# Splitting the relation-message accumulation between VectorE and a ScalarE-to-GpSimd path with a two-slot staging buffer

A Trainium2 kernel in raw Bass, reviewed for correctness before it was run.

## The reference

~~~python
import numpy as np
import jax
import jax.numpy as jnp
def _softmax(x, axis=-1):
    return jax.nn.softmax(x, axis=axis)
def _gelu(x):
    return jax.nn.gelu(x, approximate=True)
def _silu(x):
    return jax.nn.silu(x)
def _sigmoid(x):
    return jax.nn.sigmoid(x)
def _layernorm(x, axis=-1, eps=1e-05):
    m = jnp.mean(x, axis=axis, keepdims=True)
    v = jnp.var(x, axis=axis, keepdims=True)
    return (x - m) / jnp.sqrt(v + eps)
def _scatter_add(tgt, idx, src, axis=0):
    return tgt.at[idx].add(src)
def _segment_sum(src, seg, n):
    return jax.ops.segment_sum(src, seg, n)
kernel_name = 'mk_gnn_resnorm_d4_gnn_r8_03eb74'
def setup_inputs(seed: int=0):
    np.random.seed(seed)
    _w = jnp.asarray
    def _rec_inputs():
        import jax
        import jax.numpy as jnp
        _gk = jax.random.key(seed)
        x = -0.0003019 + 1 * jax.random.normal(jax.random.fold_in(_gk, 1), (1250, 1024), jnp.float32)
        _s = jax.random.randint(jax.random.fold_in(_gk, 2), (10000,), 0, 1250, jnp.int32)
        _d = jax.random.randint(jax.random.fold_in(_gk, 3), (10000,), 0, 1250, jnp.int32)
        _loop = jnp.arange(1250, dtype=jnp.int32)
        src = jnp.concatenate([_s, _d, _loop])
        dst = jnp.concatenate([_d, _s, _loop])
        _o = jnp.argsort(dst, stable=True)
        src = src[_o]
        dst = dst[_o]
        edge_type_8 = jax.random.randint(jax.random.fold_in(_gk, 13), (21250,), 0, 8, jnp.int32)
        return (x, src, dst, edge_type_8)
    x, src, dst, edge_type_8 = _rec_inputs()
    def _L0_gnn_setup():
        import jax, jax.numpy as jnp
        import numpy as np
        N = 2500
        E = 40000
        D_IN = 1024
        D_OUT = 1024
        key = jax.random.key(seed)
        k1, k2, k3, k4 = jax.random.split(key, 4)
        x = jax.random.normal(k1, (N, D_IN), dtype=jnp.float32)
        edge_index = jax.random.randint(k2, (2, E), 0, N, dtype=jnp.int64)
        W = jax.random.normal(k3, (D_OUT, D_IN), dtype=jnp.float32) * (1.0 / np.sqrt(D_IN))
        b = jax.random.normal(k4, (D_OUT,), dtype=jnp.float32) * 0.01
        return {'x': x, 'edge_index': edge_index, 'W': W, 'b': b}
    _L0_gnn_all = _L0_gnn_setup()
    _L0_gnn_in = {k: v for k, v in _L0_gnn_all.items() if k in ('W', 'b')}
    del _L0_gnn_all
    def _L1_gnn_setup():
        import jax, jax.numpy as jnp
        import numpy as np
        N_NODES = 3125
        N_EDGES = 50000
        D = 1024
        def _sage_layer(h, edge_src, edge_dst, deg_inv, W_self, W_neigh, b):
            msg = h[edge_src]
            agg = jax.ops.segment_sum(msg, edge_dst, num_segments=h.shape[0])
            mean = agg * deg_inv[:, None]
            return h @ W_self + mean @ W_neigh + b
        key = jax.random.key(seed)
        ks = jax.random.split(key, 8)
        s = 1.0 / np.sqrt(D)
        return {'x': jax.random.normal(ks[0], (N_NODES, D), dtype=jnp.float32), 'edge_src': jax.random.randint(ks[1], (N_EDGES,), 0, N_NODES, dtype=jnp.int32), 'edge_dst': jax.random.randint(ks[2], (N_EDGES,), 0, N_NODES, dtype=jnp.int32), 'W_self0': jax.random.normal(ks[3], (D, D), dtype=jnp.float32) * s, 'W_neigh0': jax.random.normal(ks[4], (D, D), dtype=jnp.float32) * s, 'b0': jnp.zeros((D,), dtype=jnp.float32), 'W_self1': jax.random.normal(ks[5], (D, D), dtype=jnp.float32) * s, 'W_neigh1': jax.random.normal(ks[6], (D, D), dtype=jnp.float32) * s, 'b1': jnp.zeros((D,), dtype=jnp.float32)}
    _L1_gnn_all = _L1_gnn_setup()
    _L1_gnn_in = {k: v for k, v in _L1_gnn_all.items() if k in ('W_self0', 'W_neigh0', 'b0', 'W_self1', 'W_neigh1', 'b1')}
    del _L1_gnn_all
    def _L2_gnn_setup():
        import jax, jax.numpy as jnp
        import numpy as np
        N = 2500
        E = 40000
        IN = 1024
        HID = 256
        H = 4
        D = HID // H
        OUT = 1024
        EPS = 1e-06
        NEG_SLOPE = 0.2
        key = jax.random.key(seed)
        ks = jax.random.split(key, 8)
        x = jax.random.normal(ks[0], (N, IN), dtype=jnp.float32)
        edge_index = jax.random.randint(ks[1], (2, E), 0, N, dtype=jnp.int64)
        s = 0.02
        return {'x': x, 'edge_index': edge_index, 'rms_w': jnp.ones((IN,), dtype=jnp.float32), 'W_down': jax.random.normal(ks[2], (IN, HID), dtype=jnp.float32) * s, 'Wl': jax.random.normal(ks[3], (HID, HID), dtype=jnp.float32) * s, 'Wr': jax.random.normal(ks[4], (HID, HID), dtype=jnp.float32) * s, 'att': jax.random.normal(ks[5], (H, D), dtype=jnp.float32) * s, 'W_up': jax.random.normal(ks[6], (HID, OUT), dtype=jnp.float32) * s}
    _L2_gnn_all = _L2_gnn_setup()
    _L2_gnn_in = {k: v for k, v in _L2_gnn_all.items() if k in ('rms_w', 'W_down', 'Wl', 'Wr', 'att', 'W_up')}
    del _L2_gnn_all
    def _L3_gnn_setup():
        import jax, jax.numpy as jnp
        import numpy as np
        N, D, R, E = (1250, 1024, 8, 10000)
        def _rgcn(x, edge_index, edge_type, weight, root, bias):
            src, dst = (edge_index[0], edge_index[1])
            msgs = x[src]
            out = x @ root + bias
            n = x.shape[0]
            for r in range(weight.shape[0]):
                mask = (edge_type == r).astype(x.dtype)
                sums = jax.ops.segment_sum(msgs * mask[:, None], dst, num_segments=n)
                cnt = jax.ops.segment_sum(mask, dst, num_segments=n)
                mean = sums / jnp.maximum(cnt, 1.0)[:, None]
                out = out + mean @ weight[r]
            return out
        key = jax.random.key(seed)
        ks = jax.random.split(key, 8)
        s = 1.0 / np.sqrt(D)
        x = jax.random.normal(ks[0], (N, D), dtype=jnp.float32)
        edge_index = jax.random.randint(ks[1], (2, E), 0, N, dtype=jnp.int64)
        edge_type = jax.random.randint(ks[2], (E,), 0, R, dtype=jnp.int64)
        weight = jax.random.normal(ks[3], (R, D, D), dtype=jnp.float32) * s
        root = jax.random.normal(ks[4], (D, D), dtype=jnp.float32) * s
        bias = jnp.zeros((D,), dtype=jnp.float32)
        w_gate = jax.random.normal(ks[5], (2 * D, D), dtype=jnp.float32) * (1.0 / np.sqrt(2 * D))
        b_gate = jnp.zeros((D,), dtype=jnp.float32)
        return {'x': x, 'edge_index': edge_index, 'edge_type': edge_type, 'weight': weight, 'root': root, 'bias': bias, 'w_gate': w_gate, 'b_gate': b_gate}
    _L3_gnn_all = _L3_gnn_setup()
    _L3_gnn_in = {k: v for k, v in _L3_gnn_all.items() if k in ('weight', 'root', 'bias', 'w_gate', 'b_gate')}
    del _L3_gnn_all
    return {'x': x, 'src': src, 'dst': dst, 'edge_type_8': edge_type_8, 'L0_gnn_W': _L0_gnn_in['W'], 'L0_gnn_b': _L0_gnn_in['b'], 'L1_gnn_W_self0': _L1_gnn_in['W_self0'], 'L1_gnn_W_neigh0': _L1_gnn_in['W_neigh0'], 'L1_gnn_b0': _L1_gnn_in['b0'], 'L1_gnn_W_self1': _L1_gnn_in['W_self1'], 'L1_gnn_W_neigh1': _L1_gnn_in['W_neigh1'], 'L1_gnn_b1': _L1_gnn_in['b1'], 'L2_gnn_rms_w': _L2_gnn_in['rms_w'], 'L2_gnn_W_down': _L2_gnn_in['W_down'], 'L2_gnn_Wl': _L2_gnn_in['Wl'], 'L2_gnn_Wr': _L2_gnn_in['Wr'], 'L2_gnn_att': _L2_gnn_in['att'], 'L2_gnn_W_up': _L2_gnn_in['W_up'], 'L3_gnn_weight': _L3_gnn_in['weight'], 'L3_gnn_root': _L3_gnn_in['root'], 'L3_gnn_bias': _L3_gnn_in['bias'], 'L3_gnn_w_gate': _L3_gnn_in['w_gate'], 'L3_gnn_b_gate': _L3_gnn_in['b_gate']}
def reference(x, src, dst, edge_type_8, L0_gnn_W, L0_gnn_b, L1_gnn_W_self0, L1_gnn_W_neigh0, L1_gnn_b0, L1_gnn_W_self1, L1_gnn_W_neigh1, L1_gnn_b1, L2_gnn_rms_w, L2_gnn_W_down, L2_gnn_Wl, L2_gnn_Wr, L2_gnn_att, L2_gnn_W_up, L3_gnn_weight, L3_gnn_root, L3_gnn_bias, L3_gnn_w_gate, L3_gnn_b_gate):
    import jax
    import jax.numpy as jnp
    def _L0_gnn_ref(x, edge_index, W, b):
        import jax, jax.numpy as jnp
        import numpy as np
        N = 2500
        E = 40000
        D_IN = 1024
        D_OUT = 1024
        num_nodes = x.shape[0]
        self_idx = jnp.arange(num_nodes, dtype=edge_index.dtype)
        ei = jnp.concatenate([edge_index, jnp.stack([self_idx, self_idx], axis=0)], axis=1)
        row, col = (ei[0], ei[1])
        h = jnp.einsum('nd,od->no', x, W) + b
        deg = jnp.zeros((num_nodes,), dtype=h.dtype).at[row].add(1.0)
        deg_inv_sqrt = deg ** (-0.5)
        norm = deg_inv_sqrt[row] * deg_inv_sqrt[col]
        msg = norm[:, None] * h[col]
        out = jax.ops.segment_sum(msg, row, num_segments=num_nodes)
        return out
    def _L1_gnn_ref(x, edge_src, edge_dst, W_self0, W_neigh0, b0, W_self1, W_neigh1, b1):
        import jax, jax.numpy as jnp
        import numpy as np
        N_NODES = 3125
        N_EDGES = 50000
        D = 1024
        def _sage_layer(h, edge_src, edge_dst, deg_inv, W_self, W_neigh, b):
            msg = h[edge_src]
            agg = jax.ops.segment_sum(msg, edge_dst, num_segments=h.shape[0])
            mean = agg * deg_inv[:, None]
            return h @ W_self + mean @ W_neigh + b
        N = x.shape[0]
        deg = jax.ops.segment_sum(jnp.ones_like(edge_dst, dtype=x.dtype), edge_dst, num_segments=N)
        deg_inv = 1.0 / jnp.maximum(deg, 1.0)
        h = jax.nn.relu(_sage_layer(x, edge_src, edge_dst, deg_inv, W_self0, W_neigh0, b0))
        out = _sage_layer(h, edge_src, edge_dst, deg_inv, W_self1, W_neigh1, b1)
        return out
    def _L2_gnn_ref(x, edge_index, rms_w, W_down, Wl, Wr, att, W_up):
        import jax, jax.numpy as jnp
        import numpy as np
        N = 2500
        E = 40000
        IN = 1024
        HID = 256
        H = 4
        D = HID // H
        OUT = 1024
        EPS = 1e-06
        NEG_SLOPE = 0.2
        n = x.shape[0]
        ms = jnp.mean(jnp.square(x), axis=-1, keepdims=True)
        x = x * jax.lax.rsqrt(ms + EPS) * rms_w
        x = x @ W_down
        loop = jnp.arange(n, dtype=edge_index.dtype)
        src = jnp.concatenate([edge_index[0], loop])
        dst = jnp.concatenate([edge_index[1], loop])
        xl = (x @ Wl).reshape(n, H, D)
        xr = (x @ Wr).reshape(n, H, D)
        msg = xl[src] + xr[dst]
        act = jnp.where(msg > 0, msg, NEG_SLOPE * msg)
        e = jnp.einsum('ehd,hd->eh', act, att)
        m = jax.ops.segment_max(e, dst, num_segments=n)
        p = jnp.exp(e - m[dst])
        denom = jax.ops.segment_sum(p, dst, num_segments=n)
        alpha = p / (denom[dst] + 1e-16)
        out = jax.ops.segment_sum(alpha[..., None] * xl[src], dst, num_segments=n)
        out = out.reshape(n, HID)
        return out @ W_up
    def _L3_gnn_ref(x, edge_index, edge_type, weight, root, bias, w_gate, b_gate):
        import jax, jax.numpy as jnp
        import numpy as np
        N, D, R, E = (1250, 1024, 8, 10000)
        def _rgcn(x, edge_index, edge_type, weight, root, bias):
            src, dst = (edge_index[0], edge_index[1])
            msgs = x[src]
            out = x @ root + bias
            n = x.shape[0]
            for r in range(weight.shape[0]):
                mask = (edge_type == r).astype(x.dtype)
                sums = jax.ops.segment_sum(msgs * mask[:, None], dst, num_segments=n)
                cnt = jax.ops.segment_sum(mask, dst, num_segments=n)
                mean = sums / jnp.maximum(cnt, 1.0)[:, None]
                out = out + mean @ weight[r]
            return out
        u = _rgcn(x, edge_index, edge_type, weight, root, bias)
        z = jnp.concatenate([u, x], axis=1) @ w_gate + b_gate
        h = jnp.tanh(u) * z + x * (1.0 - z)
        return h
    edge_index = jnp.stack([src, dst])
    x = _layernorm(x + _L0_gnn_ref(x, edge_index, L0_gnn_W, L0_gnn_b), axis=-1)
    x = _layernorm(x + _L1_gnn_ref(x, src, dst, L1_gnn_W_self0, L1_gnn_W_neigh0, L1_gnn_b0, L1_gnn_W_self1, L1_gnn_W_neigh1, L1_gnn_b1), axis=-1)
    x = _layernorm(x + _L2_gnn_ref(x, edge_index, L2_gnn_rms_w, L2_gnn_W_down, L2_gnn_Wl, L2_gnn_Wr, L2_gnn_att, L2_gnn_W_up), axis=-1)
    x = _layernorm(x + _L3_gnn_ref(x, edge_index, edge_type_8, L3_gnn_weight, L3_gnn_root, L3_gnn_bias, L3_gnn_w_gate, L3_gnn_b_gate), axis=-1)
    return x
_drawn_inputs = setup_inputs
def setup_inputs(seed=0):
    import zlib
    import numpy as np
    out = dict(_drawn_inputs(seed))
    spreads = {'L1_gnn_b0': (0.0, 0.1),
     'L1_gnn_b1': (0.0, 0.1),
     'L2_gnn_rms_w': (1.0, 0.6),
     'L3_gnn_bias': (0.0, 0.1),
     'L3_gnn_b_gate': (0.0, 0.1)}
    factors = {'L0_gnn_b': 3.615, 'L2_gnn_Wr': 64.0, 'L2_gnn_att': 55.842}
    for name, (base, spread) in spreads.items():
        noise = np.random.default_rng([zlib.crc32(name.encode()), seed]).standard_normal(out[name].shape)
        drawn = base * np.exp(spread * noise) if base else spread * noise
        out[name] = jnp.asarray(drawn.astype(out[name].dtype))
    for name, factor in factors.items():
        out[name] = (out[name] * factor).astype(out[name].dtype)
    return out
~~~

## The kernel before

This version passed the check below.

Parts that the change does not touch are left out, as marked.

~~~python
from contextlib import ExitStack
import concourse.bass as bass
from concourse import mybir
F32 = mybir.dt.float32
F32R = mybir.dt.float32r
F16 = mybir.dt.float16
I32 = mybir.dt.int32
ALU = mybir.AluOpType
ACT = mybir.ActivationFunctionType
AX = mybir.AxisListType
N = 1250
D = 1024
NT = 10
EP = 128
ET = 167
E_LAST = 41
NREL = 8
ROWS = [128] * 9 + [98]
CH = [(0, 418), (418, 416), (834, 416)]
TPAD = 1280
LN_EPS = 1e-5
RMS_EPS = 1e-6
NEG = -3.0e38
XS = 1024.0
WHOLE = 1.5 * 2.0 ** 23
KB = 1024
BASE = 16512
NX, NL, NZ, NB, NPT, LAG = 4, 4, 10, 3, 11, 5
NG, LAST_B = 3, (ET - 1) // NB
ORDER = ([0] * 3 + [1, 0] * 3 + [2, 1, 0] * ET)[:ET]
TURN_D = (8, 9, 2, 3, 4, 5, 6, 7, 0, 1)
NBR = 7
NFR = NBR
YS = 56.0
BH = 2 * NBR
NS, NU = 16, 4
HS = 1024 * YS
NMX = 48
FOLD = [range(4 * n - 4, 4 * n) if 0 < n < 7 else range(24 + 88 * (n - 7) // 10, 24 + 88 * (n - 6) // 10) if 0 < n < 17 else range(0)
        for n in range(20)]
ONE_HOT = [range(0, E_LAST), range(E_LAST, 85), range(85, 129), range(129, ET)]
TALL = [NT] * BH
def behind(t):
    return min(max(int((t - 6) / (4.3 * NB)), 0), LAST_B)
SPLIT_SLAB = [behind(0 if q < NS else 31 + 52 * ((q - NS) // 8) + 3.25 * ((q - NS) % 8 + 1)) for q in range(16 * NBR)]
COUNTED = [range(t, min(t + 14, ET)) for t in range(0, ET, 14)]
GROUPS, GT = 51, 4
TILES = GROUPS * GT
NPAD = TILES * 128
FAR = 1 << 20
SOON = 96
NGB, NUB, NYB, NOH, NZX, NLW = 6, 5, 3, 4, 3, 4
LATE_SET = (0, 0, 0, 0, 1, 0)
AHEAD = 3
BESIDE = [[] for _ in range(GROUPS)]
for n in range(AHEAD, 30):
    BESIDE[44 * (n - AHEAD) // 27].append((3 + n // NT, n % NT))
BEFORE = [(3 + n // NT, n % NT) for n in range(AHEAD)]
LATE_AT = {**{g: 32 + g for g in range(8)}, **{g: 28 + g for g in range(12, 20)}}
GATE_AT = 43
PIECES = [[b] if b < NMX else [] for b in range(LAST_B + 1)]
EARLY_MX = {1: ((1, 0),), 2: ((1, 1), (1, 2)), 3: ((2, 0),), 4: ((2, 1),), 5: ((2, 2),), 6: ((3, 0),), 7: ((3, 1),), 8: ((3, 2),)}
# ... lines 63 to 113 left out
def program(nc, x, xt, src, dst, ety, w0, b0, ws0, wn0, bb0, ws1, wn1, bb1, rmsw, wdown, wl, wr, att, wup, wupt,
            wslab, wroot, bias, wgx, wgu, bgate, out):
    ctx = ExitStack()
    with ctx:
        def at(name, shape, dt, kb):
            return nc.alloc_sbuf_tensor_at(name, shape, dt, offset=BASE + int(kb * KB))
        def dram(name, shape, dt=F32):
            return nc.dram_tensor(name, shape, dt, kind="Internal").ap()
        T0 = [dram(f"T0_{i}", (TPAD, N)) for i in range(3)]
        CT = dram("CT", (128, 80))
        PT = dram("PT", (NPAD, 4), I32)
        GI = dram("GI", (1, GROUPS), I32)
        OH = dram("OH", (GROUPS, 128, GT, 128), F16)
        YD = dram("YD", (NREL * N, D))
        X3 = dram("X3", (N, D))
        ZX = dram("ZX", (N, D))
        EM = dram("EM", (TPAD, N * 4))
        X1 = dram("X1", (N, D))
        X2 = dram("X2", (N, D))
        HD = dram("HD", (N, D))
        ZD = dram("ZD", (N, D))
        BD = dram("BD", (N + 1, N))
        XL = dram("XL", (N, 256))
        XR = dram("XR", (N, 256))
        UD = dram("UD", (NBR, N, D))
        VD = dram("VD", (NBR, 2, 128, D))
        signals = []
        def steps(name):
            s = Signal(ctx.enter_context(nc.semaphore(name)))
            signals.append(s)
            return s
        def landed(name):
            s = Signal(ctx.enter_context(nc.semaphore(name)), 16)
            signals.append(s)
            return s
        P, V, A, G = steps("tensor_done"), steps("vector_done"), steps("scalar_done"), steps("gpsimd_done")
# ... lines 150 to 176 left out
        psum = Banks([ctx.enter_context(nc.psum_tensor(f"ps{i}", [128, 512], F32)) for i in range(8)], P.h)
# ... lines 178 to 207 left out
        O = 19.5
# ... lines 209 to 310 left out
        mx = at("mx", [128, 3, 4], F32, O + 69.5)
        rd = at("rd", [128, 2, 4], F32, O + 69.5625)
        z3 = [at(f"z3{i}", [128, D], F32, O + 4 * i) for i in range(NT)]
        gsh = at("gsh", [128, 2, N], F32R, O + 160.25)
        gsl = at("gsl", [128, 2, N], F32R, O + 170.25)
        vv = [at(f"vv{i}", [128, 2, 2, D], F32R, O + (112, 96)[i]) for i in range(2)]
        uu = [at(f"uu{i}", [128, D], F32, O + 128 + 4 * i) for i in range(NUB)]
        yo = [at(f"yo{i}", [128, D], F32, O + 148 + 4 * i) for i in range(NYB)]
        x3t = at("x3t", [128, 8, 2, N], F16, O + 40)
        lw = [at(f"lw{i}", [128, 512], F32, O + 180.25 + 2 * i) for i in range(NLW)]
        ls = [[at(f"ls{a}{k}", [128, 2, 512], F16, O + 80 + 16 * a + 2 * k) for k in range(8)] for a in range(2)]
        total = at("total", [128, NT * D], F32, O)
        sums = [total[:, 512 * j:NT * D] for j in range(2)]
        which = [at(f"which{i}", [128, GT, 128], F16, 1 + i) for i in range(2)]
        hot = [at(f"hot{i}", [128, GT, 128], F16, O + 160.25 + i) for i in range(NOH)]
        yg = [at(f"yg{i}", [128, D], F32, O + 112 + 4 * i) for i in range(NGB)]
        yp = [at(f"yp{i}", [128, 2, D], F16, O + 136 + 4 * i) for i in range(NGB)]
        zs = [at(f"zs{i}", [128, 512], F32, O + 166 + 2 * i) for i in range(NZX)]
        w1 = at("w1", [128, 8, 2, D], F32R, O + 40)
        uT = [at(f"uT{i}", [128, 2, 8, 128], F32R, O + 104 + 8 * i) for i in range(2)]
        th = [at(f"th{i}", [128, D], F32, O + 120 + 4 * i) for i in range(2)]
        zz = [at(f"zz{i}", [128, D], F32, O + 128 + 4 * i) for i in range(2)]
        on = [at(f"on{i}", [128, D], F32, O + 136 + 4 * i) for i in range(3)]
        xr = [at(f"xr{i}", [128, D], F32, O + 164.25 + 4 * i) for i in range(3)]
        zr = [at(f"zr{i}", [128, D], F32, O + 176.25 + 4 * i) for i in range(3)]
        bgr = at("bgr", [128, D], F32, 7)
        sage_weights = ((wn0, ws0), (wn1, ws1))
        diag = EM.rearrange("a (b h) -> (a b) h", h=4)
        heads = [(i, h) for i in range(NT) for h in range(4)]
        late = [wslab[2 * NBR + h] for h in range(2)] + [wroot[h] for h in range(2)] + [wgx[h] for h in range(2)] + [wgu[h] for h in range(2)]
        def groups_of(k0):
            return list(range(4 * k0, min(4 * k0 + 4, NT)))
        def four(ps, r):
            return ps[:, :].rearrange("p (m c) -> p m c", m=4)[:, :, 0:r]
        def tensor(pe):
            w = Waits(pe)
            psum.start()
# ... lines 348 to 666 left out
            def late_unit(u, i):
                c, r = slice(128 * i, 128 * i + ROWS[i]), ROWS[i]
                ps = psum.take("late", u, i)
                w.wait_ge(*V("x3T", i))
                w.wait_ge(*psum.empty("late", u, i))
                for k in range(8):
                    t = ls[LATE_SET[u]][k]
                    w.wait_ge(*V("late", 8 * u + k))
                    pe.matmul(ps[0:r, :], x3t[:, k, 0, c], t[:, 0, :], start=(k == 0), stop=False)
                    pe.matmul(ps[0:r, :], x3t[:, k, 0, c], t[:, 1, :], start=False, stop=False)
                    ins = pe.matmul(ps[0:r, :], x3t[:, k, 1, c], t[:, 0, :], start=False, stop=(k == 7))
                ins.then_inc(*P.tick("late", u, i))
            def turn_x3(i):
                w.wait_ge(*A("x3", i))
# ... lines 681 to 700 left out
            for g in range(GROUPS):
                for j in range(2):
                    psum.take("sums", g, j)
                w.wait_ge(*oh_in[g % NOH](g))
                for m in range(GT):
                    t = GT * g + m
                    w.wait_ge(*V("yl", t))
                    for h in range(2):
                        for j in range(2):
                            if m == 0 and h == 0:
                                w.wait_ge(*psum.empty("sums", g, j))
                            ins = pe.matmul(psum.at("sums", g, j)[:, :], hot[g % NOH][:, m, :],
                                            yp[t % NGB][:, h, 512 * j:512 * j + 512], start=(m == 0 and h == 0),
                                            stop=(m == GT - 1 and h == 1))
                    ins.then_inc(*P.tick("used", t))
                P.at["sums", g] = P.n
                for u, i in BESIDE[g]:
                    late_unit(u, i)
            def turn_u(i):
                r = ROWS[i]
                w.wait_ge(*V("u"))
                for h in range(2):
                    ps = psum.take("uT", i, h)
                    w.wait_ge(*psum.empty("uT", i, h))
                    turn(ps, [(ps[:, 128 * m:128 * m + r], sums[0][0:r, D * i + 512 * h + 128 * m:D * i + 512 * h + 128 * m + 128],
                               ident[0:r, 0:r]) for m in range(4)]).then_inc(*P.tick("uT", i, h))
            def gate(i):
                r, t = ROWS[i], uT[i % 2]
                w.wait_ge(*V("uT", i))
                for j in range(2):
                    o = slice(512 * j, 512 * j + 512)
                    ps = psum.take("zg", i, j)
                    w.wait_ge(*psum.empty("zg", i, j))
                    for k in range(8):
                        w.wait_ge(*V("late", 48 + 8 * j + k))
                        pe.matmul(ps[0:r, :], t[:, 0, k, 0:r], w1[:, k, 0, o], start=(k == 0), stop=False)
                        pe.matmul(ps[0:r, :], t[:, 0, k, 0:r], w1[:, k, 1, o], start=False, stop=False)
                        ins = pe.matmul(ps[0:r, :], t[:, 1, k, 0:r], w1[:, k, 0, o], start=False, stop=(k == 7))
                    ins.then_inc(*P.tick("zg", i, j))
            turn_u(0)
# ... lines 741 to 766 left out
        def vector(dve):
# ... lines 768 to 813 left out
            def low_fold(q):
# ... lines 815 to 817 left out
                dve.tensor_reduce(out=wmx[:, q:q + 1], in_=rf[q % 6][:, :], axis=AX.X, op=ALU.max,
                                  apply_absolute_value=True).then_inc(*V.tick("sf", q))
            def whole(to, by):
                w.wait_ge(*V.now())
                dve.tensor_scalar(out=to, in0=to, scalar1=1.0 / by, scalar2=None, op0=ALU.mult).then_inc(*V.tick())
                w.wait_ge(*V.now())
                dve.tensor_scalar(out=to, in0=to, scalar1=WHOLE, scalar2=None, op0=ALU.add).then_inc(*V.tick())
                w.wait_ge(*V.now())
                dve.tensor_scalar(out=to, in0=to, scalar1=WHOLE, scalar2=None, op0=ALU.subtract).then_inc(*V.tick())
                w.wait_ge(*V.now())
            def cells():
# ... lines 829 to 1384 left out
            w.wait_ge(*V.now())
            dve.tensor_reduce(out=yscale[:, 0:1], in_=sbw[:, 1, :], axis=AX.X, op=ALU.max).then_inc(*V.tick())
            def largest(j):
                w.wait_ge(*sx_in(j))
# ... lines 1389 to 1417 left out
            def maxima0(h):
                r = ROWS[0]
                w.wait_ge(*em_in[0](0))
                dve.tensor_reduce(out=mx[0:r, 0, h:h + 1], in_=eb[0][0:r, :, h], axis=AX.X, op=ALU.max,
                                  negate=True).then_inc(*V.tick("mx", 0, h))
            def maxima(i, part):
                if not 0 < i < NT:
                    return
# ... lines 1426 to 1518 left out
            def late_scales():
# ... lines 1520 to 1523 left out
                w.wait_ge(*V.now())
                dve.tensor_tensor(yscale[:, 0:1], yscale[:, 0:1], lscale[:, 1, 0:1], ALU.max).then_inc(*V.tick())
                w.wait_ge(*V.now())
                dve.reciprocal(lscale[:, 1, :], lscale[:, 1, :]).then_inc(*V.tick("lscale"))
                dve.reciprocal(yscale[:, 1:2], yscale[:, 0:1]).then_inc(*V.tick())
                w.wait_ge(*recs_in("recs"))
                w.wait_ge(*V.now())
# ... lines 1531 to 1542 left out
            def low_late(q):
                t = ls[LATE_SET[q // 8]][q % 8]
                w.wait_ge(*A("late", q))
                dve.scalar_tensor_tensor(out=t[:, 1, :], in0=lw[q % NLW][:, :], scalar=lscale[:, 1, q // 16:q // 16 + 1],
                                         in1=t[:, 0, :], op0=ALU.mult, op1=ALU.subtract).then_inc(*V.tick("late", q))
            def add_root(u, i):
                r, c = ROWS[i], slice(D * i + 512 * (u - 2), D * i + 512 * (u - 2) + 512)
                w.wait_ge(*P("late", u, i))
                w.wait_ge(*A("sums", i))
                dve.scalar_tensor_tensor(out=sums[0][0:r, c], in0=psum.at("late", u, i)[0:r, :], scalar=lscale[0:r, 0, 1:2],
                                         in1=sums[0][0:r, c], op0=ALU.mult, op1=ALU.add).then_inc(
                    *psum.taken_out(V, "late", u, i))
            for r in range(NBR):
# ... lines 1556 to 1562 left out
                        low_late(8 * (r - 3) + i - 1)
                if r in (1, 2):
                    for i in range(5 * r - 5, 5 * r):
                        turned_rows("x3T", i)
                if r == 5:
                    for i in range(NT):
                        add_root(2, i)
            for u, i in BEFORE:
                add_root(u, i)
            def low_gathered(t):
                a = t % NGB
                w.wait_ge(*A("yh", t))
                dve.scalar_tensor_tensor(out=yp[a][:, 1, :], in0=yg[a][:, :], scalar=recs[:, t, 2:3], in1=yp[a][:, 0, :],
                                         op0=ALU.mult, op1=ALU.subtract).then_inc(*V.tick("yl", t))
            def add_sums(g):
                first = dve.value_load(turns[0:1, g:g + 1], min_val=0, max_val=D * (NT - 1))
                w.wait_ge(*P("sums", g))
                w.wait_ge(*V.now())
                for j in range(2):
                    to = sums[j][:, bass.ds(first, 512)]
                    dve.scalar_tensor_tensor(out=to, in0=psum.at("sums", g, j)[:, :], scalar=yscale[:, 0:1], in1=to,
                                             op0=ALU.mult, op1=ALU.add).then_inc(*psum.taken_out(V, "sums", g, j))
            def low_gate(n):
                q, k, c = 48 + n, n % 8, slice(512 * (n // 8), 512 * (n // 8) + 512)
                w.wait_ge(*A("late", q))
                dve.tensor_tensor(w1[:, k, 1, c], lw[q % NLW][:, :], w1[:, k, 0, c].bitcast(F32), ALU.subtract).then_inc(
                    *V.tick("late", q))
            for i in range(NT):
                w.wait_ge(*A("sums", i))
            for g in range(GROUPS):
                for t in range(GT * g, GT * g + GT):
                    low_gathered(t)
                if g in LATE_AT:
                    low_late(LATE_AT[g])
                if g > 0:
                    add_sums(g - 1)
                    for u, i in BESIDE[g - 1]:
                        if u < 4:
                            add_root(u, i)
                if g >= GATE_AT:
# ... lines 1603 to 1642 left out
        def scalar(act):
# ... lines 1644 to 1687 left out
            for i in range(NT):
                r = ROWS[i]
                for j in range(2):
                    c = slice(512 * j, 512 * j + 512)
                    act.mul(yhi[0:r, i, c], yraw[0:r, i, c], dis[0:r, i:i + 1]).then_inc(*A.tick("yhi", i, j))
            def turned_rows(stage, i, split):
                r = ROWS[i]
                for h in range(2):
# ... lines 1696 to 1698 left out
                    if stage in ("x2T", "x3T"):
                        to = (x16 if stage == "x2T" else x3t)
                        act.mul(to[:, 4 * h:4 * h + 4, 0, 128 * i:128 * i + r], pv, XS).then_inc(*A.tick(stage, i, h))
                    elif split:
                        if stage == "hT":
                            w.wait_ge(*V("ssc", 1))
                        act.mul(xh16[s], pv, XS if stage == "xT" else ssc[:, 1, 2:3]).then_inc(*A.tick(stage, i, h))
                    else:
                        act.activation(xT[s], pv, ACT.Copy).then_inc(*psum.taken_out(A, stage, i, h))
# ... lines 1708 to 1737 left out
            def high_weights(layer, n, q):
                for m in range(2):
# ... lines 1740 to 1751 left out
                    w.wait_ge(*V("ssc", layer))
                    act.mul(wb[n][:, 0, :, 128 * m:128 * m + 128], wp[a][:, :, :], ssc[:, layer, n:n + 1]).then_inc(
                        *A.tick("wb", layer, n, q, m))
                    w_turn[0] += 1
            def split_x1(i):
                if i < 8:
                    s = (slice(None), slice(None), slice(128 * i, 128 * i + 128))
                    w.wait_ge(*A("xT", i))
                    act.mul(xh16[s], xT[s], XS).then_inc(*A.tick("x1s", i))
            def finish_inner(q, i):
                r, n = ROWS[i], NT * q + i
# ... lines 1763 to 1800 left out
            for layer in range(2):
# ... lines 1802 to 1806 left out
                for q in range(4):
# ... lines 1808 to 1821 left out
                    for i in range(NT):
# ... lines 1823 to 1826 left out
                        else:
                            finish_outer(q, i)
                            if (q, i) == (3, 1):
                                w.wait_ge(*V("wd"))
                                act.mul(wds[:, 0, :, :], wd[:, :, :], wdm[:, 3:4]).then_inc(*A.tick("wds"))
                        if i == 3 and q < 3:
                            high_weights(layer, 0, q + 1)
# ... lines 1834 to 1839 left out
            for i in range(NT):
# ... lines 1841 to 1845 left out
                for c, o in {6: ((0, 0), (0, 1), (1, 0), (1, 1)), 9: ((2, 0), (2, 1))}.get(i, ()):
# ... lines 1847 to 1850 left out
                    w.wait_ge(*pt_fill("pt"))
                    act.mul(xd[:, o, c0:c0 + cn], psum.at("xd", c, o)[:, 0:cn], wdm[:, 2:3]).then_inc(
                        *psum.taken_out(A, "xd", c, o))
            A.at["xd",] = A.n
            for s in x2_out:
                s.at["last",] = s.n
            def high_slab(q):
# ... lines 1858 to 1866 left out
                w.wait_ge(*V("sbw"))
                act.mul(sl[q % NS][:, 0, :], sw[q % 6][:, :], sbw[:, 0, q // 16:q // 16 + 1]).then_inc(*A.tick("slab", q))
            w.wait_ge(*P("xd", 2, 1))
            for q in range(4):
# ... lines 1871 to 1891 left out
            def put_u(g, m):
# ... lines 1893 to 1898 left out
                t = psum.taken_out(A, "u", g, m)
                act.mul(ue[a][0:rm, :], psum.at("u", g, m)[0:rm, :], sbw[0:rm, 2, r:r + 1]).then_inc(*t)
                w.wait_ge(*A.now())
                act.dma_start(to, ue[a][0:rm, :]).then_inc(*u_out[a].tick(n))
            def exponentials(i, h):
                r, a, n = ROWS[i], i % 3, (4 * i + h) % 6
# ... lines 1905 to 1965 left out
            def bias_in_sums(i):
                w.wait_ge(*P("x3T", i, 1))
                w.wait_ge(*x3_out[i // 5]("x3"))
                w.wait_ge(*b_in("bias"))
                act.activation(sums[0][:, D * i:D * i + D], bc[:, :], ACT.Copy).then_inc(*A.tick("sums", i))
            y_turn = [0]
            def place_y():
# ... lines 1973 to 1977 left out
            def put_y(r, i):
# ... lines 1979 to 1981 left out
                a, to = place_y()
                act.mul(to[0:rk, :], uu[n % NUB][0:rk, :], rsd[0:rk, i:i + 1]).then_inc(*A.tick("y", n))
                w.wait_ge(*A("y", n))
                act.dma_start(YD[N * r + 128 * i:N * r + 128 * i + rk, :], to[0:rk, :]).then_inc(*y_out[a % NYB].tick(a))
            def put_late_y(u, i):
                rk = ROWS[i]
                w.wait_ge(*P("late", u, i))
                a, to = place_y()
                act.mul(to[0:rk, 0:512], psum.at("late", u, i)[0:rk, :], lscale[0:rk, 0, 0:1]).then_inc(
                    *psum.taken_out(A, "late", u, i))
                w.wait_ge(*A.now())
                act.dma_start(YD[N * NBR + 128 * i:N * NBR + 128 * i + rk, 512 * u:512 * u + 512], to[0:rk, 0:512]).then_inc(
                    *y_out[a % NYB].tick(a))
            def high_late(q):
                u, k = q // 8, q % 8
                if u > 0:
                    w.wait_ge(*(P("late", 0, 9), P("late", 1, 9), P("late", 2, 9), P("y3", NBR - 1, 9, 1), P("late", 3, 9))[u - 1])
                w.wait_ge(*late_in[q % NLW](q))
                w.wait_ge(*V("lscale"))
                act.mul(ls[LATE_SET[u]][k][:, 0, :], lw[q % NLW][:, :], lscale[:, 1, u // 2:u // 2 + 1]).then_inc(*A.tick("late", q))
            for r in range(NBR):
                for i in range(NT):
# ... lines 2004 to 2019 left out
                s.at["last",] = s.n
            def high_gathered(t):
                a = t % NGB
                w.wait_ge(*rows_y[a](t))
                w.wait_ge(*V("recs"))
                if t >= NGB:
                    w.wait_ge(*P("used", t - NGB))
                act.mul(yp[a][:, 0, :], yg[a][:, :], recs[:, t, 2:3]).then_inc(*A.tick("yh", t))
            def put_zx(u, i):
                r, n, c = ROWS[i], NT * (u - 4) + i, slice(512 * (u - 4), 512 * (u - 4) + 512)
                a = n % NZX
                w.wait_ge(*P("late", u, i))
                if n >= NZX:
                    w.wait_ge(*zx_out[a](n - NZX))
                t = psum.taken_out(A, "late", u, i)
                act.mul(zs[a][0:r, :], psum.at("late", u, i)[0:r, :], lscale[0:r, 0, 2:3]).then_inc(*t)
                w.wait_ge(*A.now())
                act.dma_start(ZX[128 * i:128 * i + r, c], zs[a][0:r, :]).then_inc(*zx_out[a].tick(n))
            def high_gate(n):
                q, j, k = 48 + n, n // 8, n % 8
                w.wait_ge(*P("late", 5, 9))
                w.wait_ge(*late_in[q % NLW](q))
                copy(w1[:, k, 0, 512 * j:512 * j + 512], lw[q % NLW][:, :], "late", q)
            for s in y_out:
                w.wait_ge(*s("last"))
            for g in range(GROUPS):
                for t in range(GT * g, GT * g + GT):
                    high_gathered(t)
                if g in LATE_AT:
                    high_late(LATE_AT[g])
                if g > 0:
                    for u, i in BESIDE[g - 1]:
                        if u >= 4:
                            put_zx(u, i)
                if g >= GATE_AT:
                    high_gate(2 * (g - GATE_AT))
                    high_gate(2 * (g - GATE_AT) + 1)
            for s in zx_out:
                s.at["last",] = s.n
            def high_u(i):
                r = ROWS[i]
                for h in range(2):
                    w.wait_ge(*P("uT", i, h))
                    if i >= 2:
                        w.wait_ge(*P("zg", i - 2, 1))
                    copy(uT[i % 2][:, 0, 4 * h:4 * h + 4, 0:r], four(psum.at("uT", i, h), r), "uT", i, h)
            def tanh_u(i):
                r = ROWS[i]
                w.wait_ge(*V("u"))
                if i >= 2:
                    w.wait_ge(*V("mixed", i - 2))
                act.activation(th[i % 2][0:r, :], sums[0][0:r, D * i:D * i + D], ACT.Tanh).then_inc(*A.tick("tanh", i))
            def put_out(i):
                r = ROWS[i]
                root_of(rsd[:, i:i + 1], vpe[:, i:i + 1], V("vpe", "rs4", i), "rs4", i)
                w.wait_ge(*V("rs4", i))
                act.activation(on[i % 3][0:r, :], on[i % 3][0:r, :], ACT.Identity, scale=rsd[0:r, i:i + 1],
                               bias=nmr[0:r, i:i + 1]).then_inc(*A.tick("outn", i))
            high_u(0)
            tanh_u(0)
            for i in range(NT):
                if i + 1 < NT:
                    high_u(i + 1)
                    tanh_u(i + 1)
                put_out(i)
        def gpsimd(pool):
            w = Waits(pool)
            pool.memset(ei[:, :, :], 0).then_inc(*G.tick("ei"))
            pool.memset(zero_w[:, :], 0.0).then_inc(*G.tick("zero_w"))
            pool.memset(ident[:, :], 0.0).then_inc(*G.tick("ident"))
            pool.memset(lmask[:, :], 1.0).then_inc(*G.tick("lmask"))
            w.wait_ge(*G("ident"))
            pool.affine_select(out=ident[:, :], in_=ident[:, :], compare_op=ALU.not_equal, fill=1.0, base=0,
                               pattern=[[-1, 128]], channel_multiplier=1).then_inc(*G.tick())
            w.wait_ge(*G("lmask"))
            pool.affine_select(out=lmask[:, :], in_=lmask[:, :], compare_op=ALU.is_gt, fill=0.0, base=0,
                               pattern=[[-1, 128]], channel_multiplier=1).then_inc(*G.tick())
            pool.iota(step_i[:, :], pattern=[[1, 64]], base=0, channel_multiplier=0).then_inc(*G.tick())
            pool.iota(wide_i[:, :], pattern=[[1, 128]], base=0, channel_multiplier=0).then_inc(*G.tick())
            pool.iota(trash_i[:, 0:1], pattern=[[0, 1]], base=N * N, channel_multiplier=1).then_inc(*G.tick())
            pool.iota(trash_i[:, 1:2], pattern=[[0, 1]], base=NREL * N * N, channel_multiplier=1).then_inc(*G.tick())
            pool.memset(onesf[:, :], 1.0).then_inc(*G.tick("const"))
            w.wait_ge(*V("ef"))
            for n, v in ((1, N), (2, NREL)):
# ... lines 2104 to 2122 left out
            def share(t):
                if t >= 2:
                    w.wait_ge(*ct_in[t % 2](t - 2))
                pool.indirect_dma_start(
                    out=cnt[:, 1, t:t + 1], out_offset=None, in_=CT.rearrange("a b -> (a b)").rearrange("(c d) -> c d", d=1),
                    in_offset=bass.IndirectOffsetOnAxis(ap=adr[:, 1, t:t + 1], axis=0)).then_inc(*ct_in[t % 2].tick(t))
            def put_record(t):
                if t >= 2:
# ... lines 2131 to 2135 left out
            def times(t):
# ... lines 2137 to 2139 left out
                pool.indirect_dma_start(
                    out=cg[:, t:t + 1], out_offset=None, in_=BD.rearrange("a b -> (a b)").rearrange("(c d) -> c d", d=1),
                    in_offset=bass.IndirectOffsetOnAxis(ap=adr[:, 0, t:t + 1], axis=0)).then_inc(*cg_in[t % 2].tick(t))
            w.wait_ge(*ct_out("ct"))
            w.wait_ge(*V("cells"))
# ... lines 2145 to 2164 left out
            for t in range(ET):
# ... lines 2166 to 2168 left out
                for to, table, row in ((gl, XL, 0), (gr, XR, 1)):
                    pool.indirect_dma_start(
                        out=to[a][:, m, :], out_offset=None, in_=table,
                        in_offset=bass.IndirectOffsetOnAxis(ap=ei[:, row, t:t + 1], axis=0)).then_inc(
                        *rows_in[a].tick(t // NB))
                if t >= LAG:
# ... lines 2175 to 2177 left out
            for g, (i, h) in enumerate(heads):
                if h == 3:
                    r = ROWS[i]
                    w.wait_ge(*em_in[i % 3](i))
                    if g >= 6:
                        w.wait_ge(*P("pt", *heads[g - 6], 2))
                    pool.tensor_copy(pb[g % 6][0:r, :], eb[i % 3][0:r, :, h]).then_inc(*G.tick("apart", i, h))
                    if i == 0:
                        w.wait_ge(*V("rest"))
# ... lines 2187 to 2195 left out
            for a in pt_put:
                w.wait_ge(*a("last"))
            pool.iota(col_i[:, :], pattern=[[1, 128]], base=0, channel_multiplier=0).then_inc(*G.tick())
            w.wait_ge(*G.now())
            pool.tensor_copy(col[:, :], col_i[:, :]).then_inc(*G.tick())
            w.wait_ge(*G.now())
            w.wait_ge(*recs_in("recs"))
            for g in range(GROUPS):
                a = g % 2
                if g >= 2:
                    w.wait_ge(*oh_out[a](g - 2))
                for m in range(GT):
                    t = GT * g + m
                    pool.tensor_scalar(out=which[a][:, m, :], in0=col[:, :], scalar1=recs[:, t, 1:2], scalar2=None,
                                       op0=ALU.is_equal).then_inc(*G.tick("which", g))
                w.wait_ge(*G("which", g))
                pool.dma_start(OH[g], which[a][:, :, :]).then_inc(*oh_out[a].tick(g))
            for s in y_out:
                w.wait_ge(*s("last"))
            w.wait_ge(*P("y3", NBR - 1, 9, 1))
            for t in range(TILES):
                a = t % NGB
                if t >= NGB:
                    w.wait_ge(*V("yl", t - NGB))
                pool.indirect_dma_start(
                    out=yg[a][:, :], out_offset=None, in_=YD, in_offset=bass.IndirectOffsetOnAxis(ap=recs_i[:, t, 0:1], axis=0),
                    bounds_check=NREL * N - 1, oob_is_err=False).then_inc(*rows_y[a].tick(t))
            for i in range(NT):
                r = ROWS[i]
                w.wait_ge(*zx_in[i % 3](i))
                w.wait_ge(*bg_in("bgate"))
                pool.tensor_tensor(zr[i % 3][0:r, :], zr[i % 3][0:r, :], bgr[0:r, :], ALU.add).then_inc(*G.tick("zx", i))
                w.wait_ge(*A("tanh", i))
                w.wait_ge(*xr_in[i % 3](i))
                pool.tensor_tensor(th[i % 2][0:r, :], th[i % 2][0:r, :], xr[i % 3][0:r, :], ALU.subtract).then_inc(*G.tick("th", i))
        def sync(sp):
            w = Waits(sp)
            def fill(table, value, r0, r1):
                u = value.shape[1]
                n = (r1 - r0) // 128 * (table.shape[1] // u)
                return sp.dma_start(table[r0:r1, :].rearrange("(p a) (b f) -> p (a b) f", p=128, f=u),
                                    value[:, None, :].broadcast_to([128, n, u]), allow_slow_non_contiguous=False)
            def bias_rows(v):
                return sp.dma_start(bc[:, :], v.rearrange("(a n) -> a n", a=1).broadcast_to([128, D]))
            w.wait_ge(*G("ei"))
            for n, a in ((0, src), (2, ety)):
# ... lines 2242 to 2248 left out
            for n in range(36):
# ... lines 2250 to 2254 left out
                else:
                    k = (n - 20) // 2
                    to, of = (wt[:, k, :], w0[:, k, :]) if n % 2 else (xin[:, N * k:N * k + N], xt[:, N * k:N * k + N])
                    sp.dma_start(to, of).then_inc(*s.tick("w0"))
            bias_rows(b0).then_inc(*b_in.tick("b0"))
            def load_piece_of(layer, j):
# ... lines 2261 to 2361 left out
            for q in range(4):
# ... lines 2363 to 2367 left out
                if q == 2:
                    w.wait_ge(*V("turns"))
                    sp.dma_start(GI, tile_i[:, :]).then_inc(*gi_out.tick("gi"))
                for i in range(NT):
# ... lines 2372 to 2402 left out
            def load_piece(j):
                if j > 0:
                    w.wait_ge(*V("wmx2", j - 1))
                if j < NMX:
                    sp.dma_start(sx[:, :], late[j // 8][j % 8]).then_inc(*sx_in.tick(j))
            for q in range(3):
                load_slab(q)
# ... lines 2410 to 2471 left out
            def load_late(q):
                if q >= NLW:
                    w.wait_ge(*V("late", q - NLW))
                sp.dma_start(lw[q % NLW][:, :], late[q // 8][q % 8]).then_inc(*late_in[q % NLW].tick(q))
            load_up(0)
            for n in range(NUB):
# ... lines 2478 to 2482 left out
            sp.dma_start(recs_i[:, :, :], PT.rearrange("(p a) f -> p a f", p=128)).then_inc(*recs_in.tick())
            sp.dma_start(turns[:, :], GI).then_inc(*recs_in.tick("recs"))
            w.wait_ge(*P("z3", 9, 1))
            for r in range(NBR):
# ... lines 2487 to 2502 left out
            def load_hot(g):
                w.wait_ge(*oh_out[g % 2](g))
                if g >= NOH:
                    w.wait_ge(*P("sums", g - NOH))
                sp.dma_start(hot[g % NOH][:, :, :], OH[g]).then_inc(*oh_in[g % NOH].tick(g))
            w.wait_ge(*P("y3", NBR - 1, 9, 1))
            for g in range(NOH):
                load_hot(g)
            for g in range(GROUPS):
                if g + NOH < GROUPS:
                    load_hot(g + NOH)
                if g < 8:
                    load_late(36 + g)
                if 12 <= g < 16:
                    load_late(32 + g)
                if 20 <= g < 24:
                    load_late(28 + g)
                if GATE_AT <= g < GATE_AT + 6:
                    load_late(52 + 2 * (g - GATE_AT))
                    load_late(53 + 2 * (g - GATE_AT))
            def load_rows(i):
                a, r = i % 3, ROWS[i]
                if i >= 3:
                    w.wait_ge(*V("on", i - 3))
                sp.dma_start(xr[a][0:r, :], X3[128 * i:128 * i + r, :]).then_inc(*xr_in[a].tick(i))
                w.wait_ge(*V("late", 63))
                sp.dma_start(zr[a][0:r, :], ZX[128 * i:128 * i + r, :]).then_inc(*zx_in[a].tick(i))
            for s in zx_out:
                w.wait_ge(*s("last"))
            for i in range(3):
                load_rows(i)
            for i in range(NT):
                if i + 3 < NT:
                    load_rows(i + 3)
                w.wait_ge(*A("outn", i))
                sp.dma_start(out[128 * i:128 * i + ROWS[i], :], on[i % 3][0:ROWS[i], :]).then_inc(*out_put[i % 3].tick(i))
            for s in signals:
                if s.step == 16:
                    w.wait_ge(s.h, s.total)
        def count_steps():
            Signal.counted = False
# ... lines 2544 to 2565 left out
_INS = ["x", "x_t", "src", "dst", "edge_type_8", "L0_gnn_W", "L0_gnn_b", "L1_gnn_W_self0", "L1_gnn_W_neigh0", "L1_gnn_b0",
        "L1_gnn_W_self1", "L1_gnn_W_neigh1", "L1_gnn_b1", "L2_gnn_rms_w", "L2_gnn_W_down", "L2_gnn_Wl", "L2_gnn_Wr",
        "L2_gnn_att", "L2_gnn_W_up", "W_up_t", "L3_gnn_weight", "L3_gnn_root", "L3_gnn_bias", "w_gate_x", "w_gate_u", "L3_gnn_b_gate"]
_TILED = ("L1_gnn_W_self0", "L1_gnn_W_neigh0", "L1_gnn_W_self1", "L1_gnn_W_neigh1")
_SLABS = ("L3_gnn_weight", "L3_gnn_root", "w_gate_x", "w_gate_u")
def kernel(**inputs):
# ... lines 2572 to 2576 left out
    for name in _INS:
# ... lines 2578 to 2593 left out
        args.append(nc.dram_tensor(f"in_{name}", a.shape, mybir.dt.from_np(a.dtype), kind="ExternalInput").ap())
    args.append(nc.dram_tensor("out_0", (N, D), F32, kind="ExternalOutput").ap())
# ... lines 2596 to 2599 left out
~~~

## The change

The per-group accumulation of gathered relation messages ran entirely on VectorE, as two scaled adds out of PSUM per group. The new version leaves columns 512 to 1023 of each row tile on VectorE. For columns 0 to 511, ScalarE scales the PSUM bank into one of two `part` tiles and GpSimd adds that tile into `total`, at an offset loaded from `turns`. GpSimd interleaves these adds with its gather DMAs, and the readers of the finished sums also wait for GpSimd's last add.

~~~diff
--- before.py
+++ after.py
@@ -325,8 +325,9 @@
         hot = [at(f"hot{i}", [128, GT, 128], F16, O + 160.25 + i) for i in range(NOH)]
         yg = [at(f"yg{i}", [128, D], F32, O + 112 + 4 * i) for i in range(NGB)]
         yp = [at(f"yp{i}", [128, 2, D], F16, O + 136 + 4 * i) for i in range(NGB)]
         zs = [at(f"zs{i}", [128, 512], F32, O + 166 + 2 * i) for i in range(NZX)]
+        part = [at(f"part{i}", [128, 512], F32, O + 172 + 2 * i) for i in range(2)]
         w1 = at("w1", [128, 8, 2, D], F32R, O + 40)
         uT = [at(f"uT{i}", [128, 2, 8, 128], F32R, O + 104 + 8 * i) for i in range(2)]
         th = [at(f"th{i}", [128, D], F32, O + 120 + 4 * i) for i in range(2)]
         zz = [at(f"zz{i}", [128, D], F32, O + 128 + 4 * i) for i in range(2)]
@@ -718,8 +719,9 @@
                     late_unit(u, i)
             def turn_u(i):
                 r = ROWS[i]
                 w.wait_ge(*V("u"))
+                w.wait_ge(*G("u"))
                 for h in range(2):
                     ps = psum.take("uT", i, h)
                     w.wait_ge(*psum.empty("uT", i, h))
                     turn(ps, [(ps[:, 128 * m:128 * m + r], sums[0][0:r, D * i + 512 * h + 128 * m:D * i + 512 * h + 128 * m + 128],
@@ -1577,12 +1579,11 @@
             def add_sums(g):
                 first = dve.value_load(turns[0:1, g:g + 1], min_val=0, max_val=D * (NT - 1))
                 w.wait_ge(*P("sums", g))
                 w.wait_ge(*V.now())
-                for j in range(2):
-                    to = sums[j][:, bass.ds(first, 512)]
-                    dve.scalar_tensor_tensor(out=to, in0=psum.at("sums", g, j)[:, :], scalar=yscale[:, 0:1], in1=to,
-                                             op0=ALU.mult, op1=ALU.add).then_inc(*psum.taken_out(V, "sums", g, j))
+                to = sums[1][:, bass.ds(first, 512)]
+                dve.scalar_tensor_tensor(out=to, in0=psum.at("sums", g, 1)[:, :], scalar=yscale[:, 0:1], in1=to,
+                                         op0=ALU.mult, op1=ALU.add).then_inc(*psum.taken_out(V, "sums", g, 1))
             def low_gate(n):
                 q, k, c = 48 + n, n % 8, slice(512 * (n // 8), 512 * (n // 8) + 512)
                 w.wait_ge(*A("late", q))
                 dve.tensor_tensor(w1[:, k, 1, c], lw[q % NLW][:, :], w1[:, k, 0, c].bitcast(F32), ALU.subtract).then_inc(
@@ -2034,8 +2035,15 @@
                 t = psum.taken_out(A, "late", u, i)
                 act.mul(zs[a][0:r, :], psum.at("late", u, i)[0:r, :], lscale[0:r, 0, 2:3]).then_inc(*t)
                 w.wait_ge(*A.now())
                 act.dma_start(ZX[128 * i:128 * i + r, c], zs[a][0:r, :]).then_inc(*zx_out[a].tick(n))
+            def part_out(g):
+                w.wait_ge(*P("sums", g))
+                if g >= 2:
+                    w.wait_ge(*G("part", g - 2))
+                t = psum.taken_out(A, "sums", g, 0)
+                A.at["part", g] = A.n
+                act.mul(part[g % 2][:, :], psum.at("sums", g, 0)[:, :], yscale[:, 0:1]).then_inc(*t)
             def high_gate(n):
                 q, j, k = 48 + n, n // 8, n % 8
                 w.wait_ge(*P("late", 5, 9))
                 w.wait_ge(*late_in[q % NLW](q))
@@ -2047,14 +2055,16 @@
                     high_gathered(t)
                 if g in LATE_AT:
                     high_late(LATE_AT[g])
                 if g > 0:
+                    part_out(g - 1)
                     for u, i in BESIDE[g - 1]:
                         if u >= 4:
                             put_zx(u, i)
                 if g >= GATE_AT:
                     high_gate(2 * (g - GATE_AT))
                     high_gate(2 * (g - GATE_AT) + 1)
+            part_out(GROUPS - 1)
             for s in zx_out:
                 s.at["last",] = s.n
             def high_u(i):
                 r = ROWS[i]
@@ -2065,8 +2075,9 @@
                     copy(uT[i % 2][:, 0, 4 * h:4 * h + 4, 0:r], four(psum.at("uT", i, h), r), "uT", i, h)
             def tanh_u(i):
                 r = ROWS[i]
                 w.wait_ge(*V("u"))
+                w.wait_ge(*G("u"))
                 if i >= 2:
                     w.wait_ge(*V("mixed", i - 2))
                 act.activation(th[i % 2][0:r, :], sums[0][0:r, D * i:D * i + D], ACT.Tanh).then_inc(*A.tick("tanh", i))
             def put_out(i):
@@ -2211,16 +2222,29 @@
                 w.wait_ge(*G("which", g))
                 pool.dma_start(OH[g], which[a][:, :, :]).then_inc(*oh_out[a].tick(g))
             for s in y_out:
                 w.wait_ge(*s("last"))
+            def add_part(g):
+                first = pool.value_load(turns[0:1, g:g + 1], min_val=0, max_val=D * (NT - 1))
+                w.wait_ge(*A("part", g))
+                w.wait_ge(*G.now())
+                to = sums[0][:, bass.ds(first, 512)]
+                pool.tensor_tensor(to, part[g % 2][:, :], to, ALU.add).then_inc(*G.tick("part", g))
             w.wait_ge(*P("y3", NBR - 1, 9, 1))
+            w.wait_ge(*A("sums", NT - 1))
+            w.wait_ge(*V("bank", "late", 2, NT - 1))
             for t in range(TILES):
                 a = t % NGB
                 if t >= NGB:
                     w.wait_ge(*V("yl", t - NGB))
                 pool.indirect_dma_start(
                     out=yg[a][:, :], out_offset=None, in_=YD, in_offset=bass.IndirectOffsetOnAxis(ap=recs_i[:, t, 0:1], axis=0),
                     bounds_check=NREL * N - 1, oob_is_err=False).then_inc(*rows_y[a].tick(t))
+                if t % GT == 2 and t >= 14:
+                    add_part((t - 14) // GT)
+            for g in range((TILES - 14 + GT - 1) // GT, GROUPS):
+                add_part(g)
+            G.at["u",] = G.n
             for i in range(NT):
                 r = ROWS[i]
                 w.wait_ge(*zx_in[i % 3](i))
                 w.wait_ge(*bg_in("bgate"))
@@ -2521,8 +2545,10 @@
                     load_late(52 + 2 * (g - GATE_AT))
                     load_late(53 + 2 * (g - GATE_AT))
             def load_rows(i):
                 a, r = i % 3, ROWS[i]
+                if i == 2:
+                    w.wait_ge(*G("u"))
                 if i >= 3:
                     w.wait_ge(*V("on", i - 3))
                 sp.dma_start(xr[a][0:r, :], X3[128 * i:128 * i + r, :]).then_inc(*xr_in[a].tick(i))
                 w.wait_ge(*V("late", 63))
~~~

## The check

The check is the build for the chip, then a run in the instruction-level simulator with its race detector on. The run must end, and the outputs must be finite and agree with the reference within bounds. The ways it can end:

A. it passes
B. a data race: two accesses to the same memory (SBUF, PSUM or DRAM) that nothing orders, a PSUM bank conflict among them
C. a semaphore race: a wait that different increments can meet, or an increment or clear that is not ordered with a wait and can change what the wait sees
D. deadlock or hang: instructions wait on each other for ever, whether the build finds the cycle, the simulator stops, or the run times out
E. NaN or inf turns up in an output or on the way
F. wrong values: finite, but they differ from the reference by more than the check allows
G. a read of memory that was never written or still holds another tile's data, or an access out of bounds
H. the build refuses the kernel: no space, an operand or instruction that the hardware rules do not allow, or a check of the builder such as low-precision accumulation
I. the chip stops the program with an error

## The review, before the run

**Halves of `total`.** VectorE now writes only `sums[1][:, first:first+512]`. GpSimd writes only `sums[0][:, first:first+512]`. `first` is a row-tile offset in steps of D, so the two halves never meet.
- `add_root(3, i)` touches columns D·i+512 onward, which is VectorE's half.
- `add_root(2, i)` and the bias copy touch GpSimd's half. `w.wait_ge(*V("bank", "late", 2, NT - 1))` and `w.wait_ge(*A("sums", NT - 1))` order them first.
- `turn_u` and `tanh_u` wait for both `V("u")` and `G("u")`.

**PSUM.** ScalarE reads bank ("sums", g, 0) and VectorE reads ("sums", g, 1). Each goes through `taken_out` on its own engine, after `P("sums", g)`. They are separate banks, and refill goes through `psum.empty`.

**Trip counts.** Inside the gather loop `add_part` runs at t = 14, 18, …, 202, which covers g = 0..47. The tail starts at (204−14+3)//4 = 48 and covers 48..50. All 51 groups are added once. `part_out` covers 0..49 in the loop and 50 after it.

**Deadlock.** `add_part(g)` follows the issue of gather 14+4g. It needs `part_out(g)`, which ScalarE reaches after `high_gathered(4g+7)`, whose gather is already issued. `part_out(g)` waits for `G("part", g-2)`, done at t = 4g+6. No cycle found. SP's wait on `G("u")` comes after all its hot and weight loads.

**Operands.** `turns` is covered on GpSimd by the earlier `recs_in("recs")` wait. `yscale` is covered on ScalarE by `V("recs")`. GpSimd touches only SBUF. The arithmetic is the same multiply and add as before. `part` lies over the old `gsl`, but its first write follows `P("sums", 0)`, which comes after all y3 matmuls in TensorE order.

**Slot reuse inside `part`.** The wait on `G("part", g-2)` before each overwrite is right for two slots.

**Address overlap with the next stage.** This deserves the least trust. In KB above O:
- `part[0]` is 172 to 174 and `part[1]` is 174 to 176.
- `xr[i]` starts at 164.25 + 4i, so `xr[0]` is 164.25 to 168.25, `xr[1]` is 168.25 to 172.25 and `xr[2]` is 172.25 to 176.25.
- `zr` starts at 176.25, clear of both slots.

`xr[2]` covers most of `part`, and `if i == 2: w.wait_ge(*G("u"))` protects it. But `xr[1]` ends at 172.25 and so shares 172 to 172.25 with `part[0]`. That is 256 bytes per partition: columns 960 to 1023 of `xr[1]` against columns 0 to 63 of `part[0]`. `load_rows(1)` loads all 1024 columns and does not wait for `G("u")`.

What else could order it? Before issuing the `xr[1]` DMA, SP has waited for the `zx_out` totals and, in `load_rows(0)`, for `V("late", 63)`.
- The last `put_zx` belongs to `BESIDE[42]`, long before the end.
- `V("late", 63)` is `low_gate(15)`, which waits for `high_gate(15)`. ScalarE runs that at g = 50, before the trailing `part_out(GROUPS - 1)`.
- VectorE never waits for `G("part", …)`.

Group 50 is even, so `part_out(50)` writes `part[0]` and `add_part(50)` reads it. Neither is ordered with the `xr[1]` DMA. Even `add_part(48)` is not implied, because ScalarE has by then waited only for `G("part", 47)`.

The DMA can therefore overwrite values awaiting the add, or `part_out(50)` can overwrite loaded rows of X3. The race detector should report the overlap. Guarding from i == 1, or moving `part` up by 0.25 KB, would close it.

Residual risk lies in the hidden allocations and in register use by 51 `value_load` calls on GpSimd. VectorE already makes the same 51 calls.

Chances: A 4%, B 88%, C 1%, D 2%, E 0%, F 2%, G 1%, H 2%, I 0%.
Forecast: B

## The result

The version failed with a data race.

~~~text
RaceCondition: Single-core race (core 0)
WRITE(xr1_351) without proper synchronization with prior op READ(part0_338) which is Pool instruction #1709, but this WRITE is only synchronized with Pool instructions through #1705. The current op is SDMA packets on HWDGE queue of SP (qSPDynamicHW) engines 0,1,2,3,4,5,6,7,8,9,10,11,12,13,14,15 (#623 on engine 0).
Prior Instruction I-35974 :  PL TensorTensor out=[dt.float32@total_316_set:R[Pool_tmp_35977][[10240, 128], [1, 512]]] in=[dt.float32@part0_338_set:[[512, 128], [1, 512]], dt.float32@total_316_set:R[Pool_tmp_35977][[10240, 128], [1, 512]]] op=AluOpType.add  update:S[gpsimd_done]++1
Current Instruction I-1612 :  SP DMACopy out=[dt.float32@xr1_351_set:[[1024, 128], [1, 1024]]] in=[dt.float32@X3_set+131072:[[1024, 128], [1, 1024]]] queue=qSPDynamicHW mode=Copy oob_is_err=True cce_op=AluOpType.bypass single_packet=False ant_dge_precooked=True  update:S[xr_in1]+=16
~~~

## The repair

A later version passed the same check. Against the failing version:

~~~diff
--- before.py
+++ after.py
@@ -320,19 +320,19 @@
         lw = [at(f"lw{i}", [128, 512], F32, O + 180.25 + 2 * i) for i in range(NLW)]
         ls = [[at(f"ls{a}{k}", [128, 2, 512], F16, O + 80 + 16 * a + 2 * k) for k in range(8)] for a in range(2)]
         total = at("total", [128, NT * D], F32, O)
         sums = [total[:, 512 * j:NT * D] for j in range(2)]
         which = [at(f"which{i}", [128, GT, 128], F16, 1 + i) for i in range(2)]
         hot = [at(f"hot{i}", [128, GT, 128], F16, O + 160.25 + i) for i in range(NOH)]
         yg = [at(f"yg{i}", [128, D], F32, O + 112 + 4 * i) for i in range(NGB)]
         yp = [at(f"yp{i}", [128, 2, D], F16, O + 136 + 4 * i) for i in range(NGB)]
         zs = [at(f"zs{i}", [128, 512], F32, O + 166 + 2 * i) for i in range(NZX)]
-        part = [at(f"part{i}", [128, 512], F32, O + 172 + 2 * i) for i in range(2)]
+        part = [at(f"part{i}", [128, 512], F32, O + 172.25 + 2 * i) for i in range(2)]
         w1 = at("w1", [128, 8, 2, D], F32R, O + 40)
         uT = [at(f"uT{i}", [128, 2, 8, 128], F32R, O + 104 + 8 * i) for i in range(2)]
         th = [at(f"th{i}", [128, D], F32, O + 120 + 4 * i) for i in range(2)]
         zz = [at(f"zz{i}", [128, D], F32, O + 128 + 4 * i) for i in range(2)]
         on = [at(f"on{i}", [128, D], F32, O + 136 + 4 * i) for i in range(3)]
         xr = [at(f"xr{i}", [128, D], F32, O + 164.25 + 4 * i) for i in range(3)]
         zr = [at(f"zr{i}", [128, D], F32, O + 176.25 + 4 * i) for i in range(3)]
         bgr = at("bgr", [128, D], F32, 7)
         sage_weights = ((wn0, ws0), (wn1, ws1))
~~~

## Why

**The fault.** `part[0]` and `xr[1]` overlap by 256 bytes per partition. The change adds `part = [at(f"part{i}", [128, 512], F32, O + 172 + 2 * i) for i in range(2)]`, which puts `part[0]` at 172 to 174 KB above `O`. The next stage's `xr = [at(f"xr{i}", [128, D], F32, O + 164.25 + 4 * i) for i in range(3)]` puts `xr[1]` at 168.25 to 172.25 KB. The shared 0.25 KB holds columns 960 to 1023 of `xr[1]` and columns 0 to 63 of `part[0]`.

The change also adds `if i == 2:` with `w.wait_ge(*G("u"))` in `load_rows`. This guards `xr[2]`, at 172.25 to 176.25, but not `xr[1]`.

**The order of events.** The tool's current instruction reads `X3_set+131072`. That offset is 128·1024 elements, so it is `load_rows(1)`. After its last hot and weight loads and before that load, SP waits for two things in the printed code.
- The `zx_out` totals, which are finished earlier.
- `V("late", 63)`, taken in `load_rows(0)`. It leads to `high_gate(15)`, which ScalarE runs at g = 50, after `part_out(49)`. `part_out(49)` waited for `G("part", 47)`.

`part[0]` serves even groups, so the reads of it by `add_part(48)` and `add_part(50)` come after everything that the printed waits promise SP. The message says the same: the Pool read is #1709, and SP is synchronised with Pool only through #1705. ScalarE's write in `part_out(GROUPS - 1)` is unordered with the DMA in the same way, though the tool reported only the Pool read.

**The repair.** Its only changed line moves `part` to `O + 172.25 + 2 * i`. The slots become 172.25 to 174.25 and 174.25 to 176.25. `xr[1]` ends where the first begins, and `zr[0]`, at 176.25, begins where the second ends. `part` now lies wholly inside `xr[2]`.

The existing `G("u")` wait then covers it. `G.at["u",] = G.n` is set after the last `add_part`, and that add waited for `A("part", 50)`, so both the writes and the reads of `part` are behind it. `zs` ends at 172, so the move takes nothing from it.

This is a cure: the shared bytes are gone, and the remaining overlap has a wait. The later version passed the check. Changing the guard to start at i == 1 should also close it, at the price of holding back `load_rows(1)` as well (not run).

**Not settled.** The numbering of Pool instructions is not printed, so #1709 may belong to group 48 or 50. Nothing shows whether values would actually have come out wrong in this run.

## On a chip

It would be a real hazard on a chip: the Trainium skill's "Trainium Architecture — The Big Picture" says that engines run in parallel and synchronise only through semaphores, and that unsynchronised access to the same memory is a hazard. By the code, the DMA could replace 64 columns of `part[0]` before GpSimd adds them into `total`, or `part_out(50)` could overwrite 64 columns of the loaded X3 rows. How often the timing would allow either is not shown.

## The review in hindsight

The review was right, and the deciding step was to write both allocations as KB ranges: `xr[1]` ends at 172.25 and so "shares 172 to 172.25 with `part[0]`". It did not let the visible guard on `xr[2]` stand for the whole region. It then followed SP's other waits back to `G("part", 47)` and found groups 48 and 50 beyond them. The tool named the same pair, `xr1` against a Pool read of `part0`. One of its two proposed repairs, moving `part` up by 0.25 KB, is the one made.

One statement went further than its evidence: "VectorE never waits for `G("part", …)`" covers stretches of VectorE code that are left out above. The conclusion held, since the tool reports that SP was not synchronised with the Pool read it names.

## What to carry to other kernels

When a scratch buffer is placed at a hand-computed address, write its byte range beside every tile of the next stage, quarter kilobytes included. Check that the load of every tile it touches is ordered after the scratch buffer's last use, not only the load of the tile it mostly covers. For each overlap, follow the loader's waits back to the last trip of the scratch buffer's users. A wait that proves only an earlier trip does not by itself order the final ones.
